# A change to a kernel

A Trainium2 kernel in raw Bass for eight cores. Each change is traced through the code before it is run; then its result is given, and at the end why.

## The inputs

The reference program's inputs, by name, type and shape, before any split over the cores:

~~~text
L0_attn_a_hidden_states: float32 [8, 4096, 1024]
L0_attn_a_Wq: float32 [1024, 1024]
L0_attn_a_Wk: float32 [1024, 1024]
L0_attn_a_Wv: float32 [1024, 1024]
L0_attn_a_Wo: float32 [1024, 1024]
L0_attn_b_maa_x: float32 [1024]
L0_attn_b_maa_w: float32 [1024]
L0_attn_b_maa_k: float32 [1024]
L0_attn_b_maa_v: float32 [1024]
L0_attn_b_maa_r: float32 [1024]
L0_attn_b_maa_g: float32 [1024]
L0_attn_b_maa_w1: float32 [1024, 160]
L0_attn_b_maa_w2: float32 [5, 32, 1024]
L0_attn_b_Wr: float32 [1024, 1024]
L0_attn_b_Wk: float32 [1024, 1024]
L0_attn_b_Wv: float32 [1024, 1024]
L0_attn_b_Wo: float32 [1024, 1024]
L0_attn_b_gate_w1: float32 [1024, 64]
L0_attn_b_gate_w2: float32 [64, 1024]
L0_attn_b_time_decay: float32 [1024]
L0_attn_b_decay_w1: float32 [1024, 64]
L0_attn_b_decay_w2: float32 [64, 1024]
L0_attn_b_u: float32 [16, 64]
L0_attn_b_ln_g: float32 [1024]
L0_attn_b_ln_b: float32 [1024]
L0_ffn_slot_init: float32 [64, 1024]
L0_ffn_w1: float32 [2048, 512]
L0_ffn_b1: float32 [512]
L0_ffn_w2: float32 [512, 64]
L0_ffn_b2: float32 [64]
L0_ffn_tau: float32 [1]
L0_ffn_Wih: float32 [3072, 1024]
L0_ffn_Whh: float32 [3072, 1024]
L0_ffn_bih: float32 [3072]
L0_ffn_bhh: float32 [3072]
L0_ffn_wq: float32 [1024, 256]
L0_ffn_bq: float32 [256]
L0_ffn_wk: float32 [1024, 256]
L0_ffn_bk: float32 [256]
L0_ffn_wv: float32 [1024, 1024]
L0_ffn_bv: float32 [1024]
L0_ffn_ln_g: float32 [1024]
L0_ffn_ln_b: float32 [1024]
L0_ffn_wvp: float32 [1024, 1024]
L0_ffn_bvp: float32 [1024]
L0_ffn_wo: float32 [1024, 1024]
L0_ffn_bo: float32 [1024]
~~~

## The kernel

This version passes the check below. Parts that the changes do not touch are left out, as marked.

~~~python
import contextlib
import itertools
import numpy as np
import ml_dtypes
import concourse.bass as bass
import concourse.mybir as mybir
from concourse.bass_utils import run_bass_kernel_spmd
F32 = mybir.dt.float32
BF16 = mybir.dt.bfloat16
AF = mybir.ActivationFunctionType
ALU = mybir.AluOpType
AX = mybir.AxisListType
BF = ml_dtypes.bfloat16
T, D, NH, HD = 4096, 1024, 16, 64
# ... lines 15 to 25 left out
def prep_host(inputs):
# ... lines 27 to 41 left out
    sh["fbihc"] = _halves(g["L0_ffn_bih"])
# ... lines 43 to 90 left out
    u16 = np.zeros((D, NH), np.float32)
    for h in range(NH):
        u16[h * HD:(h + 1) * HD, h] = u[h]
    sh["bU16"] = np.ascontiguousarray(u16.reshape(NDC, 128, NH))
# ... lines 95 to 116 left out
class Ctx:
# ... lines 118 to 128 left out
    def inc(self, instr, name, k=1):
        instr.then_inc(self.sem[name], k)
        self.c[name] += k
        return self.c[name]
    def wait(self, eng, name, v=None):
# ... lines 134 to 147 left out
        self.on("vector", f)
        return self.c["DV"]
    def gpsync(self):
        def f(gp):
# ... lines 152 to 158 stand in the diff
        tgt = base + 5
        self.c["BAR"] = tgt
        snap = {n: self.c[n] for n in dma_sems}
        dummy = self.dummy
        def body(eng, en):
# ... lines 164 to 170 stand in the diff
            eng.wait_ge(sem, tgt)
        for en in ("tensor", "vector", "scalar", "gpsimd", "sync"):
            self.on(en, lambda eng, en=en: body(eng, en))
class Ev:
    def __init__(self, ctx, name, keys, step=1):
# ... lines 176 to 179 left out
        self.keys = list(keys)
        base = ctx.c[name]
        self.at = {k: base + (i + 1) * step for i, k in enumerate(self.keys)}
        ctx.c[name] = base + len(self.keys) * step
        self.n = 0
    def inc(self, instr, key):
        assert self.keys[self.n] == key, (self.keys[self.n], key)
        self.n += 1
        instr.then_inc(self.sem, self.step)
    def wait_ge(self, eng, key):
        eng.wait_ge(self.sem, self.at[key])
    def closed(self):
        assert self.n == len(self.keys), (self.sem, self.n, len(self.keys))
class Ahead:
    def __init__(self, ctx, stack, slot, half):
        sb = lambda n, shp, dt: ctx.sb("n_" + n, shp, dt, stack=stack)
        self.w2 = sb("w2", (128, 4, 64), BF16)
# ... lines 197 to 209 left out
        self.w1a = w[:, 0:4096].rearrange("p (a o) -> p a o", o=512)
        self.w1b = w[:, 4096:8192].rearrange("p (a o) -> p a o", o=512)
        self.e = {k: Ev(ctx, "n_" + k, range(n), 16)
                  for k, n in (("s", 1), ("w2", 1), ("w1a", 1), ("w1b", 1), ("b", 4))}
        self.x = [Ev(ctx, f"n_x{i}", range(i, 8, 4), 16) for i in range(4)]
        self.v = Ev(ctx, "n_v", ["abs", "tau0", "tau", "stau", "b2"])
class Later:
    def __init__(self, ctx, slot, half):
        self.half = half
        w = slot[:].rearrange("p a b -> p (a b)")
        self.w1a = w[:, 0:4096].rearrange("p (a o) -> p a o", o=512)
        self.e = {"w1a": Ev(ctx, "n_2w1a", [0], 16)}
        self.x = [Ev(ctx, f"n_2x{i}", [4 + i], 16) for i in range(2)]
def build(nc, sh):
    es = contextlib.ExitStack()
    blk = None
    dram = {}
    x0 = nc.dram_tensor("x0", [T, D], F32, kind="ExternalInput").ap()
    for nm, arr in sh.items():
        dt = BF16 if arr.dtype == BF else F32
        dram[nm] = nc.dram_tensor(nm, list(arr.shape), dt, kind="ExternalInput").ap()
    out = nc.dram_tensor("out", [T, D], F32, kind="ExternalOutput").ap()
    x1d = nc.dram_tensor("x1d", [T, D], F32, kind="Internal").ap()
    x2d = nc.dram_tensor("x2d", [T, D], F32, kind="Internal").ap()
# ... lines 234 to 237 left out
    x3d = nc.dram_tensor("x3d", [T, D], F32, kind="Internal").ap()
    blk = es.enter_context(nc.Block())
    ctx = Ctx(nc, blk, es)
    ctx.dummy = None
# ... lines 242 to 245 left out
    xout = sb("xout", (128, BT, 1024), F32)
# ... lines 247 to 258 left out
    def load_consts():
        n = 4 * 16
        ctx.c["LDM"] += n
        def f(sync):
            for dst, src in ((maskA, "maskA"),
# ... lines 264 to 266 left out
                sync.dma_start(out=dst[:], in_=dram[src][:, :]).then_inc(
                    ctx.sem["LDM"], 16)
        return f
    def emit_attn_a(x_in, x_out, nx, consts):
# ... lines 271 to 281 left out
        rs = sb("ars", (128, 4), F32, stack=asc)
# ... lines 283 to 286 left out
        xr = [xout[:, 0, :], xout[:, 1, :]]
# ... lines 288 to 297 left out
        order = {s: i for i, s in enumerate(steps)}
# ... lines 299 to 343 left out
        e_w = {k: [Ev(ctx, f"gld{2 * i + h}", [0], 16) for h in range(2)]
               for i, k in enumerate("qkvo")}
        e_x = [Ev(ctx, f"x{i}", range(i, 32, 4), 16) for i in range(4)]
        e_xr = [Ev(ctx, f"xr{i}", range(i, 32, 2), 16) for i in range(2)]
        e_st = [Ev(ctx, f"st{i}", range(i, 32, 2), 16) for i in range(2)]
# ... lines 349 to 351 left out
        e_rs = Ev(ctx, "pool_LR", range(36))
# ... lines 353 to 497 left out
        def dve(v):
# ... lines 499 to 509 left out
            def norm(g):
                e_rs.wait_ge(v, g)
                e_nm.inc(v.tensor_scalar(htok[:, g % 4, :], xin[:, g % 4, :],
                                         mv[:, g % 4, 0:1], rs[:, g % 4:g % 4 + 1],
                                         ALU.subtract, ALU.mult), g)
            def evict(u):
                ps = psF[uidx[u] % 2]
                kind = u[0]
                if kind == "WO":
                    b, tt, h = u[1], u[2], u[3]
                    g = 4 * b + tt
                    if h == 0:
                        e_xr[g % 2].wait_ge(v, g)
                        if g >= 2:
                            e_st[g % 2].wait_ge(v, g - 2)
# ... lines 525 to 549 left out
                elif kind == "PS":
                    nx.v.inc(v.tensor_copy(staub[:], ps[:, 8:9]), "stau")
                    ins = v.tensor_scalar(nx.smb[:], ps[:, 0:8], 1.0 / 64, None,
                                          ALU.mult)
                elif kind == "PB":
                    nx.v.wait_ge(v, "stau")
                    nx.v.inc(v.tensor_tensor(
                        b2s[:], b2s[:], staub[:, 0:1].broadcast_to([128, 64]),
                        ALU.mult), "b2")
                    ins = v.tensor_tensor(b1p[:], ps[:, 0:4], nx.b1t[:], ALU.add)
                else:
                    ins = v.tensor_tensor(xo[g % 2][:, h * 512:(h + 1) * 512],
                                          ps[:], xr[g % 2][:, h * 512:(h + 1) * 512],
                                          ALU.add)
                e_fe.inc(ins, u)
            def mask(g):
# ... lines 566 to 571 left out
                e_mk.inc(v.tensor_tensor(d, d, mb, ALU.mult), g)
            def onorm(g, par):
# ... lines 574 to 580 left out
                e_on.inc(v.tensor_tensor(
                    Otok[b % 2][:, :, 64 * h:64 * h + 64], o[:, :, 0:64],
                    rz[:, par, :].unsqueeze(2).broadcast_to([128, 4, 64]),
                    ALU.mult), (g, par))
# ... lines 585 to 605 left out
            for s in steps:
                b, p, k = s
                g = 8 * b + p
                if s == (NBLK - 1, 0, 0):
                    nx.e["b"].wait_ge(v, 3)
                    nx.v.inc(v.scalar_tensor_tensor(
                        nx.tau[0:1, 1:2], nx.tau[0:1, 0:1], -1.0,
                        nx.tau[0:1, 0:1], ALU.mult, ALU.max), "abs")
# ... lines 614 to 636 left out
        def pool(gp):
# ... lines 638 to 641 left out
            def weight(g):
                for k, w, src, h in wts.get(g, []):
                    cs = slice(h * 512, (h + 1) * 512)
                    e_w[k][h].inc(gp.dma_start(
                        out=w[:, :, cs],
                        in_=dram[src][:, cs].rearrange("(dc p) o -> p dc o", p=128)),
# ... lines 648 to 652 left out
            for i, piece, g in work:
# ... lines 654 to 661 left out
                if g == 8:
                    nx.e["s"].inc(gp.dma_start(out=S0b[0:64, :], in_=dram["fslot"][:, :]), 0)
                    nx.e["w2"].inc(gp.dma_start(
                        out=nx.w2[:], in_=dram["fw2"].rearrange("(oc p) s -> p oc s", p=128)),
                        0)
                if g == 32:
                    e_fill.wait_ge(gp, ("Q", NBLK - 1, 7))
                    for key, dst in (("w1b", nx.w1b), ("w1a", nx.w1a)):
                        nx.e[key].inc(gp.dma_start(
                            out=dst, in_=dram["f" + key].rearrange(
                                "(dc p) o -> p dc o", p=128)), 0)
                e_mv.wait_ge(gp, g)
                e_ve.inc(gp.tensor_scalar(ve[:, g % 4:g % 4 + 1],
                                          mv[:, g % 4, 1:2], 1e-5, None, ALU.add), g)
                e_ve.wait_ge(gp, g)
# ... lines 677 to 682 stand in the diff
            def ldx(g):
                if g >= 4:
                    e_nm.wait_ge(s_, g - 4)
                if g < 32:
                    e_x[g % 4].inc(s_.dma_start(
                        out=xin[:, g % 4, :], in_=x_in[g * 128:(g + 1) * 128, :]), g)
                else:
                    nx.x[g % 4].inc(s_.dma_start(
                        out=xin[:, g % 4, :],
                        in_=x_out[(g - 32) * 128:(g - 31) * 128, :]), g - 32)
            def ldr(g):
                if g >= 2:
                    e_fe.wait_ge(s_, ("WO", (g - 2) // 4, (g - 2) % 4, 1))
                e_xr[g % 2].inc(s_.dma_start(out=xr[g % 2],
                                             in_=x_in[g * 128:(g + 1) * 128, :]), g)
            def st(g):
                e_fe.wait_ge(s_, ("WO", g // 4, g % 4, 1))
                e_st[g % 2].inc(s_.dma_start(out=x_out[g * 128:(g + 1) * 128, :],
# ... lines 701 to 708 left out
            consts(s_)
# ... lines 710 to 713 left out
            for i, (dst, src) in enumerate(((nx.b1t[:], dram["fb1"][:, :]),
# ... lines 715 to 717 left out
                nx.e["b"].inc(s_.dma_start(out=dst, in_=src), i)
# ... lines 719 to 726 left out
            for u in tail:
                if u[0] == "WO" and u[3] == 1:
                    g = 4 * u[1] + u[2]
# ... lines 730 to 737 stand in the diff
        blk.gpsimd(pool)
        blk.sync(sp)
        for e in ([e_bn, e_mv, e_ve, e_rs, e_nm, e_fill, e_fe, e_sc, e_ex, e_mk,
                   e_pv, e_rc, e_on] + e_x + e_xr + e_st
# ... lines 742 to 748 stand in the diff
        hfe = [hfeat, fsb("hf1", (128, NDC, BLK), BF16)]
        htok2 = fsb("htok2", (128, BT, 1024), BF16)
        xo2 = xout[:, 0:2, :].rearrange("p a b -> p (a b)").bitcast(BF16)
# ... lines 752 to 754 left out
        hts = ht4 + hts + xo4 if first else \
# ... lines 756 to 766 left out
        w2 = nx.w2 if first else fsb("w2", (128, 4, 64), BF16)
        Wx = [fsb(f"Wx{i}", (128, NDC, 1024), BF16) for i in range(3)]
        sT = nx.sT if first else fsb("sT", (128, 8, 64), BF16)
# ... lines 770 to 772 left out
        rs = fsb("rs", (128, 2), F32)
# ... lines 774 to 785 left out
        if first:
            bhb = xout[0:1, 2:4, :].rearrange("p a b -> p (a b)").bitcast(BF16)
            hst = [aT[:, 3072 - i * 1024:4096 - i * 1024].bitcast(F32)
# ... lines 789 to 798 left out
        w1a = w0[:, 0:4096].rearrange("p (a o) -> p a o", o=512)
# ... lines 800 to 815 left out
        def around(b):
# ... lines 817 to 819 left out
            return [
                ("GM", b, 0), ("LS", n[1]), ("LR", n[1]), ("TA", b - 1),
# ... lines 822 to 824 left out
                ("GM", b, 2), ("LS", n[2]), ("LR", n[2]), ("TB", b - 1),
                ("LT", n[1]),
                ("GM", b, 3), ("LS", n[3]), ("LN", n[2]), ("LR", n[3]),
                ("LN", n[3]),
                ("LT", n[2]), ("LS", m0), ("LR", m0),
# ... lines 830 to 834 left out
        order = []
        for b in range(-2, NBLK + 1):
            for t in around(b):
                lim = 32 if t[0] in ("LS", "LR", "LN", "LT", "SI") else NBLK
                if t[0] == "H" and not (first and 3 <= b <= 5):
                    continue
                if t[0] in ("LS", "LR", "LN") and t[1] < 4:
# ... lines 842 to 849 left out
        g_lr = ev("pool_LR", of("LR"))
        e_ve = ev("ve", of("LR") + ["mid"])
        e_bn = ev("bn", of("LS"))
        e_lg = ev("lg", of("TA"))
# ... lines 854 to 857 left out
        e_x = [ev(f"x{i}", range(i + (8 if first or i < 2 else 4), 32, 4), 16) for i in range(4)]
        if not first:
# ... lines 860 to 874 left out
            e_st = ev("st0", range(32), 16)
        wparts = {"1": 0 if first else 1, "qk": 2, "v": 1, "vp": 1, "o": 1}
        e_w = {k: ev(f"gld{i}", range(n), 16)
               for i, (k, n) in enumerate(wparts.items())}
# ... lines 879 to 881 left out
        if first:
# ... lines 883 to 885 left out
            e_hl = [ev(f"xr{i}", [i], 16) for i in range(2)]
# ... lines 887 to 895 left out
        mg = ev("mid_g", ["rs"])
# ... lines 897 to 900 left out
        if not first:
# ... lines 902 to 904 left out
        def pe(t):
            def tr(ps, src, n):
                for dc in range(NDC):
                    mm = t.transpose(ps[:, dc * n:(dc + 1) * n],
                                     src[:, dc * 128:(dc + 1) * 128],
                                     identb[0:n, 0:n])
                return mm
            for tok in order:
# ... lines 913 to 940 left out
                elif k == "GM":
                    b, oc = tok[1], tok[2]
                    i = gidx[tok]
                    if i >= 2:
                        u = fF[i - 2]
                        if u[0] == "H":
                            d_["H"].wait_ge(t, u)
# ... lines 948 to 959 stand in the diff
                                      hfe[b % 2][:, dc, :],
                                      start=(dc == 0), stop=(dc == NDC - 1))
                    p_["GM"].inc(mm, tok)
# ... lines 963 to 968 stand in the diff
                        for oc in range(4):
                            mm = t.matmul(psL[:, tt * 64:(tt + 1) * 64],
                                          Gf[:, oc, tt * 128:(tt + 1) * 128],
                                          w2[:, oc, :], start=(oc == 0),
# ... lines 973 to 1012 left out
            def tr4(ps, src):
                for c in range(4):
                    mm = t.transpose(ps[:, c * 128:(c + 1) * 128],
                                     src[:, c * 128:(c + 1) * 128], identb[:])
# ... lines 1017 to 1030 left out
            for i, key in ((0, "gr"), (2, "gn"), (1, "gz")):
                e_wih[i].wait_ge(t, 0)
                if key == "gz":
                    mvv.wait_ge(t, "gr")
                mp.inc(rows64(psF[i % 2] if i < 2 else psC[:, 512:1024], slots,
                              Wih[i]), key)
# ... lines 1037 to 1040 left out
            for j, key in ((0, "q"), (1, "k")):
# ... lines 1042 to 1047 left out
                mp.inc(mm, key)
# ... lines 1049 to 1083 left out
            if first:
# ... lines 1085 to 1096 left out
        def act(a):
# ... lines 1098 to 1136 left out
            if first:
                return
            for g in range(32):
                p2v.wait_ge(a, (g, 1))
                e_st.inc(a.dma_start(out=x_out[g * 128:(g + 1) * 128, :],
                                     in_=xs[g]), g)
        def dve(v):
            def vt(ins, key):
                mvv.inc(ins, key)
                mvv.wait_ge(v, key)
            for tok in order:
                k = tok[0]
                if k == "LS":
                    g = tok[1]
                    if g < (8 if first else 6):
# ... lines 1152 to 1159 left out
                elif k == "LN":
# ... lines 1161 to 1163 left out
                    g_lr.wait_ge(v, ("LR", g))
                    d_["LN"].inc(v.tensor_scalar(
                        hts[g % 12], xt[g % 4], mv[:, g % 2, 0:1],
                        rs[:, g % 2:g % 2 + 1], ALU.subtract, ALU.mult), tok)
                elif k == "TA":
# ... lines 1169 to 1172 left out
                    e_lg.inc(v.scalar_tensor_tensor(
                        lgt[:], psL[:, 0:256].rearrange("p (a s) -> p a s", s=64),
                        staub[:, 0:1], b2s[:].unsqueeze(1).broadcast_to([128, 4, 64]),
                        ALU.mult, ALU.add), tok)
                    e_lg.wait_ge(v, tok)
# ... lines 1178 to 1188 left out
                elif k == "TB":
# ... lines 1190 to 1192 left out
                    for tt in range(BT):
                        ins = v.scalar_tensor_tensor(
                            lgt[:, tt, :], mr[:, tt, :], -1.0e38, ex[:, tt, :],
                            ALU.is_lt, ALU.mult, accum_out=sm[:, tt:tt + 1])
# ... lines 1197 to 1200 left out
                    d_["TB"].inc(v.tensor_tensor(
                        alpha[:, 4 * b:4 * b + 4, :], lgt[:],
                        rc[:].unsqueeze(2).broadcast_to([128, 4, 64]), ALU.mult),
                        tok)
                elif k == "AT":
                    b = tok[1]
                    if first and b in (4, 6):
# ... lines 1208 to 1211 left out
                elif k == "H":
# ... lines 1213 to 1215 left out
                    if j < 2:
                        e_hl[j].wait_ge(v, j)
                        ins = v.tensor_tensor(hst[j], ps[:], hst[j], ALU.add)
                    else:
                        e_hs[0].wait_ge(v, 0)
                        ins = v.tensor_copy(hst[0], ps[:])
# ... lines 1222 to 1229 left out
            vt(v.tensor_scalar(sib, psC[:, 0:512], sst[:, 1:2], None, ALU.mult), "si")
# ... lines 1231 to 1239 left out
            vt(v.tensor_tensor(T1, Cr, Hn, ALU.mult), "rn")
# ... lines 1241 to 1247 left out
            vt(v.tensor_tensor(T2, Cz, T2, ALU.mult), "z*")
# ... lines 1249 to 1254 left out
            for j, key in ((0, "q"), (1, "k")):
                mp.wait_ge(v, key)
                mvv.inc(v.tensor_tensor(
# ... lines 1258 to 1260 left out
                    ALU.add), key)
# ... lines 1262 to 1265 left out
            vt(v.tensor_scalar(sst[0:64, 3:4], sst[0:64, 2:3], -0.0625, None,
                               ALU.mult), "nmax")
            ma.wait_ge(v, "exp")
            vt(v.reciprocal(sst[0:64, 5:6], sst[0:64, 4:5]), "arec")
            vt(v.tensor_scalar(at[:], ae[:].unsqueeze(1).broadcast_to([64, 2, 64]),
                               sst[0:64, 5:6], None, ALU.mult), "atb")
# ... lines 1272 to 1277 left out
            vt(v.scalar_tensor_tensor(sst[:, 7:8], sst[:, 6:7], sst[:, 6:7],
                                      sst[:, 7:8], ALU.mult, ALU.add), "ms")
            mp.wait_ge(v, "ms")
            vt(v.tensor_scalar(sst[:, 8:10], psE[:, 0:2], 0.5, None, ALU.mult), "mean")
            vt(v.scalar_tensor_tensor(sst[:, 10:11], sst[:, 8:9], sst[:, 8:9],
                                      sst[:, 9:10], ALU.mult, ALU.subtract), "nvar")
            mg.wait_ge(v, "rs")
            vt(v.tensor_scalar(T2, T1, sst[:, 8:9], rs[:, 0:1],
                               ALU.subtract, ALU.mult), "n")
            e_w["ln"].wait_ge(v, 1)
            vt(v.tensor_tensor(T1, T2, lng, ALU.mult), "g")
# ... lines 1289 to 1301 left out
            if first:
# ... lines 1303 to 1312 left out
        def pool(gp):
            gp.memset(mhalf[:], -0.5)
            def rows(src):
                return src.rearrange("(dc p) o -> p dc o", p=128)
            if not first:
                e_w["1"].inc(gp.dma_start(
# ... lines 1319 to 1324 stand in the diff
                        out=Wih[i][:],
                        in_=rows(dram["fWhhT"][:, i * 1024:(i + 1) * 1024])), 0)
            calls = [(e_w["v"], 0, wv_[:], nx.half["fwv"][:, :]),
                     (e_w["vp"], 0, wvp_[:], nx.half["fwvp"][:, :]),
                     (e_w["o"], 0, wo_[:], nx.half["fwo"][:, :])]
            if not first:
# ... lines 1331 to 1336 left out
            for tok in order:
                if tok[0] == "LR":
# ... lines 1339 to 1344 left out
                    g_lr.inc(gp.tensor_tensor(rs[:, g % 2:g % 2 + 1],
                                              ve[:, g % 2:g % 2 + 1], mhalf[:],
                                              ALU.pow), tok)
                    for e, n, dst, src in itertools.islice(calls, 1):
                        e.inc(gp.dma_start(out=dst, in_=rows(src)), n)
# ... lines 1350 to 1355 left out
            if first:
                for j, key, last in ((1, "k", "gr"), (2, "r", "gz"), (3, "o", "gz")):
                    mp.wait_ge(gp, last)
                    bw_pre[key].inc(gp.dma_start(
                        out=W[j][:], in_=rows(dram["bW" + key])), 0)
            mvv.wait_ge(gp, "nvar")
            e_ve.inc(gp.tensor_scalar(ve[:, 0:1], sst[:, 10:11], -1.0, 1e-5,
# ... lines 1363 to 1375 stand in the diff
            e_w["b"].inc(s_.dma_start(out=bq[:, 2:4], in_=dram["fbk"][:, :]), 1)
            e_w["b"].inc(s_.dma_start(out=bvp[:], in_=dram["fbvp"][:, :]), 2)
            def ldy(gs):
                for g in gs:
                    e_y[grp[g]].inc(s_.dma_start(
                        out=xs[g], in_=x_in[g * 128:(g + 1) * 128, :]), g)
            for tok in order:
                if tok[0] == "LN" and tok[1] + 4 < 32:
                    ldx(tok[1] + 4)
                    if not first and tok[1] == 27:
# ... lines 1386 to 1396 stand in the diff
            if first:
                e_hs[0].wait_ge(s_, 2)
                e_hs[1].wait_ge(s_, 1)
            p_["GM"].wait_ge(s_, ("GM", NBLK - 2, 3))
            if not first:
                p_["SI"].wait_ge(s_, ("SI", 23))
                ldy(groups[1])
            for i, (dst, src) in enumerate(((Cr, ghd[:, 0:512]),
                                            (Cz, ghd[:, 512:1024]),
                                            (Cn, dram["fbihc"][:, 1024:1536]),
                                            (Hn, ghd[:, 1024:1536]))):
                e_w["ca"].inc(s_.dma_start(out=dst, in_=src), i)
            p_["GM"].wait_ge(s_, ("GM", NBLK - 1, 3))
            for i, (dst, src) in enumerate(((S0f[0:64, :], dram["fslot"][:, 0:512]),
# ... lines 1411 to 1413 left out
                e_w["bc"].inc(s_.dma_start(out=dst, in_=src), i)
            for i, (dst, src) in enumerate(((lng, "flngc"), (lnb, "flnbc"))):
                e_w["ln"].inc(s_.dma_start(out=dst, in_=dram[src][:, :]), i)
            if not first:
# ... lines 1418 to 1421 left out
            if first:
                for g in range(2):
                    bw_pre["x"][g].inc(s_.dma_start(
                        out=xt[g], in_=x_in[g * 128:(g + 1) * 128, :]), g)
# ... lines 1426 to 1428 left out
            for key, n in (("gr", 5), ("gn", 6), ("gz", 7), ("k", 8), ("v", 9),
                           ("sv1", 10)):
                mp.wait_ge(s_, key)
                ldy(groups[n])
            e_st.wait_ge(s_, 31)
# ... lines 1434 to 1439 left out
    def emit_attn_b(x_in, x_mid, x_out, bw_pre, nx):
# ... lines 1441 to 1450 left out
        gw2, dw2 = gd2[0:64, :], gd2[64:128, :]
        gwo = bsb("gwo", (64, 1024), BF16)
        dw1 = bsb("dw1", (128, 8, 64), BF16)
        u16 = bsb("u16", (128, 8, 16), BF16)
# ... lines 1455 to 1477 left out
        S = bsb("S", (128, 8, 64), F32)
# ... lines 1479 to 1485 left out
        rs = bsb("rs", (128, 2), F32)
# ... lines 1487 to 1496 left out
        xr = [xin[:, 2, :], xin[:, 3, :]]
        ysq = xout[:, 0, :]
# ... lines 1499 to 1501 left out
        yg = htok[:, 2, :]
# ... lines 1503 to 1510 left out
        def around(n, eng):
            c = 2 * n
            return {
# ... lines 1514 to 1565 left out
                "pool": [
                    ("MX", n, 2, 0), ("MX", n, 2, 1), ("RS", c), ("SA", c + 1),
                    ("MX", n + 1, 0, 0), ("DV", c + 1), ("MX", n + 1, 0, 1),
                    ("MX", n + 1, 0, 2), ("MX", n + 1, 0, 3), ("RS", c + 1),
                    ("MX", n + 1, 1, 0), ("MX", n + 1, 1, 1), ("LR", c + 5),
                    ("MX", n + 1, 1, 2), ("MX", n + 1, 1, 3), ("AL", n + 1),
                    ("RK", c + 2), ("XX", n + 2), ("LR", c + 6), ("SA", c + 2),
# ... lines 1573 to 1579 left out
        by_tile = {"LT", "LS", "LR", "LN", "WO", "ST", "P2", "S2"}
        by_chunk = {"W", "Y", "SQ", "E", "SA", "SU", "SB", "RD", "RS", "YN", "G",
# ... lines 1582 to 1588 left out
        pool_k = ("LR", "XX", "MX", "AL", "RK", "DV", "SA", "RS")
        kinds_of = {"pe": pe_k, "act": act_k, "dve": dve_k, "pool": pool_k,
                    "sp": ("S2", "LN", "ST")}
        def listed(eng):
            order = []
            for n in range(-5, NB2 + 5):
                for t in around(n, eng):
                    lim = 32 if t[0] in by_tile or t[0] in by_chunk else NB2
                    if t[0] in ("LS", "LR", "LN"):
# ... lines 1598 to 1602 left out
        order = {e: listed(e) for e in kinds_of}
# ... lines 1604 to 1623 left out
        def mix_done(eng, n, pr):
            ts = [t for t in of("pool", "MX") if t[1:3] == (n, pr) and not hyb(t)]
            if ts:
                g_["MX"].wait_ge(eng, ts[-1])
# ... lines 1628 to 1642 left out
        def mm_free(eng, tok):
            i = mxi[tok]
            if i >= 2:
                u = mxs[i - 2]
                (d_ma if hyb(u) else g_["MX"]).wait_ge(eng, u)
# ... lines 1648 to 1653 left out
        g_ = {k: Ev(ctx, "pool_" + k, [t for t in of("pool", k)
# ... lines 1655 to 1657 left out
        e_rs = Ev(ctx, "b_rs", of("pool", "LR"))
# ... lines 1659 to 1662 left out
        e_st = [Ev(ctx, f"st{i}", range(i, 32, 2), 16) for i in range(2)]
        e_s2 = [Ev(ctx, f"s2_{i}", range(i, 32, 2), 16) for i in range(2)]
        wparts = {"mw1": 1, "mw2": 3, "dw": 2, "gw": 1, "u": 1}
        e_w = {k: Ev(ctx, f"gld{i}", range(n), 16)
               for i, (k, n) in enumerate(wparts.items())}
# ... lines 1668 to 1673 left out
        e_g2m = Ev(ctx, "b_g2m", ["mul"])
        e_g2v = Ev(ctx, "b_g2v", ["ev", "cp0", "cp1"])
        e_g2p = Ev(ctx, "b_g2p", ["tp", "mm0", "mm1"])
        e_lg = Ev(ctx, "wld3", range(3), 16)
# ... lines 1678 to 1706 left out
        def add_mix(eng, tok):
            n, pr, s = tok[1], tok[2], tok[3]
            mm = mm_[mxi[tok] % 2]
            if pr < 2:
                dst = mixb[:, 0:2, 2 * s:2 * s + 2, :] if pr == 0 else \
# ... lines 1712 to 1721 left out
        def pe(t):
            for tok in order["pe"]:
# ... lines 1724 to 1839 left out
                elif k == "D":
# ... lines 1841 to 1843 left out
                    g_["RK"].wait_ge(t, ("RK", tok[1]))
# ... lines 1845 to 1875 left out
                elif k == "Y":
# ... lines 1877 to 1881 left out
                    g_["DV"].wait_ge(t, ("DV", q))
# ... lines 1883 to 1930 left out
                if tok == GATE:
                    e_g2m.wait_ge(t, "mul")
# ... lines 1933 to 1948 left out
        def act(a):
            e_w["sm"].wait_ge(a, 1)
            for tok in order["act"]:
# ... lines 1952 to 1956 left out
                if k == "LT":
                    n, c = tok[1] // 2, tok[1] % 2
                    if c == 0 and n >= 1:
                        g_["XX"].wait_ge(a, ("XX", n - 1))
# ... lines 1961 to 1965 left out
                    src = bank(tok)[:].bitcast(BF16).rearrange(
                        "p (a q) -> p a q", q=128)
                    if c == 1:
                        a.activation(hfx[(n + 1) % 2][:, :, 0:1],
                                     src[:, :, 127:128], AF.Identity)
                    ins = a.activation(hf[n % 2][:, :, c * 128:(c + 1) * 128],
                                       src, AF.Identity)
                elif k == "XA":
                    n = tok[1]
                    g_["XX"].wait_ge(a, ("XX", n))
# ... lines 1976 to 1988 left out
                elif k == "LN":
# ... lines 1990 to 1995 left out
                    g_["LR"].wait_ge(a, ("LR", g))
                    dst, x = (htk[g % 2], xi[g % 2]) if g < 32 else \
                        (ha[g - 32], xa[g - 32])
                    ins = a.activation(dst, x, AF.Identity,
                                       bias=nm[:, g % 2:g % 2 + 1],
                                       scale=rs[:, g % 2:g % 2 + 1])
# ... lines 2002 to 2033 left out
                elif k in ("K", "R"):
                    n, o2 = tok[1], tok[2]
                    dst = kf if k == "K" else rf
                    if o2 == 0 and n > 0:
                        d_["MU"].wait_ge(a, ("MU", 2 * n - 1))
                        g_["RK"].wait_ge(a, ("RK", 2 * n - 1))
                        a_["RB"].wait_ge(a, ("RB", 2 * n - 1))
                    p_[k].wait_ge(a, tok)
                    ins = a.activation(
                        dst[:, 2 * o2:2 * o2 + 2, :],
# ... lines 2044 to 2057 left out
                elif k == "EX":
# ... lines 2059 to 2064 left out
                    if part == 0:
                        g_["AL"].wait_ge(a, ("AL", q // 2))
# ... lines 2067 to 2071 left out
                    else:
                        o0 = 4 * (part - 2)
                        if part == 3:
                            if q >= 2:
                                g_["SA"].wait_ge(a, ("SA", q - 2))
# ... lines 2077 to 2092 left out
                elif k == "SQ":
# ... lines 2094 to 2097 left out
                    ins = a.activation(ysq, psY[:].rearrange("p a b -> p (a b)"),
# ... lines 2099 to 2107 left out
        def dve(v):
            ysv = ysq.rearrange("p (a b j) -> p a b j", a=2, j=64)
            def centre(dc):
                x = xr[dc % 2]
# ... lines 2112 to 2117 left out
                e_cv.inc(v.scalar_tensor_tensor(
                    Wv[:, dc, :].rearrange("p (h j) -> p h j", j=64),
                    gn[:].unsqueeze(2).broadcast_to([128, 16, 64]), -1.0 / 64,
                    x3, ALU.mult, ALU.add), dc)
            for tok in order["dve"]:
# ... lines 2123 to 2126 left out
                if tok == ("XXX", 0):
# ... lines 2128 to 2133 left out
                    v.memset(cib[:, 0:1], 0.0)
                    m3 = m01[:].rearrange("p (a t) -> p a t", t=128)
                    v.memset(m3[:, :, 1:128], 1.0)
                    v.memset(m3[:, :, 0:1], 0.0)
# ... lines 2138 to 2143 stand in the diff
                    g, h = tok[1], tok[2]
                    if h == 0:
                        e_x[g % 2].wait_ge(v, g)
                    p_["P2"].wait_ge(v, tok)
# ... lines 2148 to 2167 left out
                elif k == "MX":
                    n, pr, s = tok[1], tok[2], tok[3]
                    mm = mm_[mxi[tok] % 2]
                    if hyb(tok):
                        a_["MX"].wait_ge(v, tok)
                        src = mm[:]
                    else:
                        mm_free(v, tok)
                        p_["MX"].wait_ge(v, tok)
                        src = pbank(tok)[:].rearrange("p a q -> p (a q)")
                    if pr < 2:
                        m4 = mm[:].rearrange("p (a q) -> p a q", a=2)
                        ins = v.tensor_tensor(
                            m4, src.rearrange("p (a q) -> p a q", a=2),
                            xx[:, 2 * s:2 * s + 2, :].rearrange(
                                "p a q -> p (a q)").unsqueeze(1).broadcast_to(
                                [128, 2, 512]), ALU.mult)
                    else:
                        ins = v.tensor_tensor(
                            mm[:], src, xx[:, 4 * s:4 * s + 4, :].rearrange(
                                "p a q -> p (a q)"), ALU.mult)
# ... lines 2189 to 2195 left out
                elif k == "PW":
# ... lines 2197 to 2200 left out
                    ins = v.tensor_tensor_scan(
                        cib[:, 1 + o2 * 512:1 + (o2 + 1) * 512], m01[:],
                        bank(tok)[:], 0.0, ALU.mult, ALU.add)
                elif k == "MU":
# ... lines 2205 to 2214 left out
                    v.tensor_tensor(khf[:], ksl, res[2][:], ALU.mult)
                    v.scalar_tensor_tensor(kbase[:, :, c, :], res[1][:],
                                           3.73324200e32, ksl, ALU.min, ALU.mult)
                    ins = v.tensor_tensor(rbase[:, :, c, 1:128], rsl[:, :, 1:128],
                                          res[0][:, :, 1:128], ALU.mult)
                elif k == "D":
                    q = tok[1]
                    if q >= 2:
                        g_["DV"].wait_ge(v, ("DV", q - 2))
                    p_["D"].wait_ge(v, tok)
                    ins = v.tensor_copy(dsb[:, q % 2, :], bank(tok)[:, 0:16])
                elif k == "W":
                    q, hh = tok[1], tok[2]
                    if hyb(tok):
                        a_["W"].wait_ge(v, tok)
                        src = Pb[:, hh, :, :, :]
                    else:
# ... lines 2232 to 2234 left out
                        src = pbank(tok)[:].rearrange("p a (j t) -> p a j t", t=128)
                    ins = v.tensor_tensor(
                        Pb[:, hh, :, :, :], src,
                        maskB[:, :].unsqueeze(1).unsqueeze(1).broadcast_to(
                            [128, 2, 4, 128]), ALU.mult)
                elif k == "SU":
                    q = tok[1]
                    g_["SA"].wait_ge(v, ("SA", q))
# ... lines 2243 to 2246 left out
                elif k == "RD":
                    q = tok[1]
                    if q > 0:
                        g_["RS"].wait_ge(v, ("RS", q - 1))
                    a_["SQ"].wait_ge(v, ("SQ", q))
                    ins = v.reduce_sum(gn[:].unsqueeze(2),
                                       ysq.rearrange("p (h j) -> p h j", j=64), AX.X)
                elif k == "YN":
                    q = tok[1]
                    g_["RS"].wait_ge(v, ("RS", q))
                    ins = v.tensor_tensor(
                        ysq.rearrange("p (h j) -> p h j", j=64),
                        psY[:].rearrange("p a (h j) -> p (a h) j", j=64),
                        rstd[:].unsqueeze(2).broadcast_to([128, 16, 64]), ALU.mult)
                elif k == "G":
# ... lines 2262 to 2267 left out
                    ins = v.tensor_tensor(
                        yg.rearrange("p (a b j) -> p a b j", b=2, j=64)[:, :, par, :],
                        ysv[:, par, :, :],
                        bank(tok)[:].rearrange("p (a j) -> p a j", j=64), ALU.mult)
                else:
# ... lines 2273 to 2276 left out
                    x = xr[q % 2][:, h * 512:(h + 1) * 512]
                    ins = v.tensor_tensor(x, bank(tok)[:], x, ALU.add)
                d_[k].inc(ins, tok)
                if tok == GATE:
# ... lines 2281 to 2284 left out
                    for h in range(2):
                        e_g2p.wait_ge(v, f"mm{h}")
                        e_g2v.inc(v.tensor_copy(gwo[:, h * 512:(h + 1) * 512],
# ... lines 2288 to 2294 stand in the diff
                    ("mw2", mw2[0][:], dram["bmw2a"][:, :]),
# ... lines 2296 to 2307 stand in the diff
                        out=nx.w1a, in_=dram["fw1a"].rearrange(
                            "(dc p) o -> p dc o", p=128)), 0)
                if k == "LR":
# ... lines 2311 to 2318 left out
                    e_rs.inc(gp.tensor_tensor(rs[:, g % 2:g % 2 + 1],
                                              ve[:, g % 2:g % 2 + 1],
                                              mhalf[:, 0:1], ALU.pow), tok)
                    e_rs.wait_ge(gp, tok)
                    ins = gp.tensor_scalar(nm[:, g % 2:g % 2 + 1],
                                           mv[:, g % 2, 0:1],
                                           rs[:, g % 2:g % 2 + 1], -1.0,
                                           ALU.mult, ALU.mult)
# ... lines 2327 to 2337 stand in the diff
                    a_["LT"].wait_ge(gp, ("LT", 2 * n + 1))
                    h = hfx[n % 2]
                    ins = gp.tensor_tensor(xx[:], h[:, :, 0:BL], h[:, :, 1:BL + 1],
# ... lines 2341 to 2349 left out
                elif k == "AL":
# ... lines 2351 to 2354 left out
                    last = cib[:, 1:8 * BL + 1].rearrange(
                        "p (a b t) -> p a b t", b=2, t=128)[:, :, :, 127]
                    ins = gp.tensor_scalar(ALb[:], last, -1.0, None, ALU.mult)
                elif k == "RK":
# ... lines 2359 to 2364 left out
                    ins = gp.tensor_tensor(rk[:], rf[:, :, c * 128:(c + 1) * 128],
                                           kf[:, :, c * 128:(c + 1) * 128], ALU.mult)
                elif k == "DV":
# ... lines 2368 to 2375 left out
                    ins = gp.tensor_tensor(
# ... lines 2377 to 2379 left out
                        dsb[:, c, :].rearrange("p (a b) -> p b a", b=2).unsqueeze(
                            3).broadcast_to([128, 2, 8, 64]), ALU.mult)
                elif k == "SA":
# ... lines 2383 to 2386 left out
                    ins = gp.tensor_tensor(
                        S[:], S[:], alx[:, :, q % 2:q % 2 + 1].broadcast_to(
                            [128, 8, 64]), ALU.mult)
                else:
                    d_["RD"].wait_ge(gp, ("RD", tok[1]))
                    e_gv.inc(gp.tensor_scalar(gv[:], gn[:], 6.4e-4, None,
                                              ALU.add), tok)
                    e_gv.wait_ge(gp, tok)
                    ins = gp.tensor_tensor(
# ... lines 2396 to 2401 stand in the diff
                    p_["V"].wait_ge(s_, ("V", NB2 - 1, 1, 1))
                    p_["GW"].wait_ge(s_, ("GW", NB2 - 1))
                    p_["R"].wait_ge(s_, ("R", NB2 - 1, 3))
# ... lines 2405 to 2407 left out
                if g >= 32:
                    e_x[g % 2].inc(s_.dma_start(
                        out=xa[g - 32], in_=x_out[(g - 32) * 128:(g - 31) * 128, :]), g)
                    return
                e_x[g % 2].inc(s_.dma_start(out=xi[g % 2],
                                            in_=x_in[g * 128:(g + 1) * 128, :]), g)
# ... lines 2414 to 2417 left out
            def ldr(g):
                if g >= 2:
                    e_st[g % 2].wait_ge(s_, g - 2)
                e_s2[g % 2].wait_ge(s_, g)
                e_xr[g % 2].inc(s_.dma_start(out=xr[g % 2],
# ... lines 2423 to 2425 left out
            e_lg.inc(s_.dma_start(out=ysq[0:64, :], in_=dram["bgw2"][:, :]), 0)
            e_lg.inc(s_.dma_start(out=xr[0][0:64, :], in_=dram["blng"][:, :]), 1)
            e_lg.inc(s_.dma_start(out=xr[1][0:64, :], in_=dram["blnb"][:, :]), 2)
# ... lines 2429 to 2432 left out
            e_g2m.wait_ge(s_, "mul")
            for dc in range(8):
                if dc >= 2:
                    e_cv.wait_ge(s_, dc - 2)
                e_wv[dc % 2].inc(s_.dma_start(
                    out=xr[dc % 2], in_=dram["bWv"][dc * 128:(dc + 1) * 128, :]), dc)
# ... lines 2439 to 2441 left out
            for tok in order["sp"]:
# ... lines 2443 to 2446 left out
                elif tok[0] == "ST":
                    g = tok[1]
                    d_["WO"].wait_ge(s_, ("WO", g, 1))
                    e_st[g % 2].inc(s_.dma_start(
                        out=x_out[g * 128:(g + 1) * 128, :], in_=xr[g % 2]), g)
                    if g + 2 < 32:
                        ldr(g + 2)
                    if g == 28:
                        ldx(34)
                        ldx(35)
                        for i in range(2):
                            a_["LN"].wait_ge(s_, ("LN", 32 + i))
# ... lines 2459 to 2487 stand in the diff
    sh, xs = prep_host(inputs)
    nc = bass.Bass("TRN2", target_bir_lowering=False)
    nc, ctx = build(nc, sh)
    in_maps = [dict(sh, x0=xs[i]) for i in range(8)]
# ... lines 2492 to 2494 left out
~~~

## The check

Each version is built for the chip and then run in the instruction-level simulator with its race detector on. The run must end, and the outputs must be finite and agree with the reference within bounds. A version can fail by a data race, a semaphore race, a deadlock, NaN or inf, wrong values, a read of memory that it has not written, or a refusal by the build. The simulator fills memory that was never written with NaN and refuses most reads of bytes that still belong to an earlier tile.

## Change 1, to the kernel above

~~~diff
--- before.py
+++ after.py
@@ -152,7 +152,7 @@
             self.inc(gp.engine_nop(), "GP")
         self.on("gpsimd", f)
         return self.c["GP"]
-    def barrier(self):
+    def barrier(self, last=False):
         sem = self.sem["BAR"]
         dma_sems = ["LDM"]
         base = self.c["BAR"]
@@ -164,7 +164,7 @@
             for n in dma_sems:
                 if snap[n]:
                     eng.wait_ge(self.sem[n], snap[n])
-            if en == "sync":
+            if en == "sync" or en == "gpsimd" and not last:
                 eng.sem_inc(sem, 1)
             else:
                 eng.drain().then_inc(sem, 1)
@@ -677,6 +677,7 @@
                 e_rs.inc(gp.tensor_tensor(rs[:, g % 4:g % 4 + 1],
                                           ve[:, g % 4:g % 4 + 1], mhalf[:],
                                           ALU.pow), g)
+            e_rs.wait_ge(gp, 35)
             for nm in nx.half:
                 nx.h[nm].wait_ge(gp, nx.h[nm].keys[-1])
         def sp(s_):
@@ -730,8 +731,6 @@
                     st(g)
                     if g + 2 < 32:
                         ldr(g + 2)
-            for i in range(2):
-                e_st[i].wait_ge(s_, 30 + i)
         blk.tensor(pe)
         blk.scalar(act)
         blk.vector(dve)
@@ -742,7 +741,8 @@
                   + [e for es_ in e_w.values() for e in es_]):
             e.closed()
         asc.close()
-    def emit_ffn(x_in, x_out, tag, first, bw_pre=None, nx=None):
+        return e_st
+    def emit_ffn(x_in, x_out, tag, first, stored, bw_pre=None, nx=None):
         fsc = contextlib.ExitStack()
         fsb = lambda n, shp, dt: ctx.sb(tag + n, shp, dt, stack=fsc)
         ev = lambda n, keys, step=1: Ev(ctx, n, keys, step)
@@ -948,12 +948,8 @@
                         else:
                             a_["GM"].wait_ge(t, u)
                     if oc == 0:
-                        if b == 0 and first:
+                        if b == 0:
                             nx.e["w1a"].wait_ge(t, 0)
-                            nx.e["w2"].wait_ge(t, 0)
-                        elif b == 0:
-                            nx.e["w1a"].wait_ge(t, 0)
-                            e_w["1"].wait_ge(t, 0)
                         a_["LT"].wait_ge(t, ("LT", 4 * b + 3))
                     for dc in range(NDC):
                         mm = t.matmul(psF[i % 2][:], w1a[:, dc, oc * 128:(oc + 1) * 128],
@@ -963,6 +959,8 @@
                 elif k == "LM":
                     b = tok[1]
                     a_["GM"].wait_ge(t, ("GM", b, 3))
+                    if b == 0:
+                        (nx.e["w2"] if first else e_w["1"]).wait_ge(t, 0)
                     if b > 0:
                         d_["TA"].wait_ge(t, ("TA", b - 1))
                     for tt in range(BT):
@@ -1319,6 +1317,8 @@
                     out=w2[:],
                     in_=dram["fw2"].rearrange("(oc p) s -> p oc s", p=128)), 0)
             else:
+                for i in range(2):
+                    stored[i].wait_ge(gp, 30 + i)
                 e_0["bh"].inc(gp.dma_start(out=bhb[:, 0:3072], in_=dram["fbhh"][:, :]), 0)
                 for i in range(3):
                     e_whh[i].inc(gp.dma_start(
@@ -1363,13 +1363,20 @@
                                       ALU.mult, ALU.add), "mid")
             e_ve.wait_ge(gp, "mid")
             mg.inc(gp.tensor_tensor(rs[:, 0:1], ve[:, 0:1], mhalf[:], ALU.pow), "rs")
+            mg.wait_ge(gp, "rs")
         def sp(s_):
             def ldx(g):
                 if g >= 8:
                     d_["LN"].wait_ge(s_, ("LN", g - 4))
+                if g in ((30, 31) if first else (6, 7)):
+                    stored[g % 2].wait_ge(s_, 30 + g % 2)
                 e_x[g % 4].inc(s_.dma_start(out=xt[g % 4],
                                             in_=x_in[g * 128:(g + 1) * 128, :]), g)
-            if not first:
+            if first:
+                for i in range(2):
+                    e_hl[i].inc(s_.dma_start(
+                        out=hst[i], in_=dram["fbihc"][:, i * 512:(i + 1) * 512]), i)
+            else:
                 for g in (6, 7):
                     ldx(g)
             e_w["b"].inc(s_.dma_start(out=bq[:, 0:2], in_=dram["fbq"][:, :]), 0)
@@ -1386,11 +1393,6 @@
                         ldy(groups[0])
                 elif tok[0] == "H":
                     j = hs_i[tok]
-                    if j == 0:
-                        for i in range(2):
-                            e_hl[i].inc(s_.dma_start(
-                                out=hst[i],
-                                in_=dram["fbihc"][:, i * 512:(i + 1) * 512]), i)
                     d_["H"].wait_ge(s_, tok)
                     e_hs[j % 2].inc(s_.dma_start(
                         out=ghd[:, j * 512:(j + 1) * 512], in_=hst[j % 2]), j)
@@ -2138,6 +2140,10 @@
                     e_ini.inc(v.engine_nop(), "dve")
                     e_ini.wait_ge(v, "dve")
                     e_w["sm"].wait_ge(v, 1)
+                    e_lg.wait_ge(v, 2)
+                    v.tensor_tensor(gw2, ysq[0:64, :], xr[0][0:64, :], ALU.mult)
+                    e_g2m.inc(v.tensor_tensor(yg[0:64, :], ysq[0:64, :],
+                                              xr[1][0:64, :], ALU.mult), "mul")
                 if k not in dve_k:
                     continue
                 if k == "P2":
@@ -2288,7 +2294,7 @@
                                                psY[0:64, 1, :]), f"cp{h}")
         def pool(gp):
             gp.memset(mhalf[:], -0.5)
-            for key, dst, src in (
+            consts = [
                     ("mw1", mw1[:], dram["bmw1"].rearrange("(dc p) o -> p dc o", p=128)),
                     ("dw", dw1[:], dram["bdw1"].rearrange("(dc p) o -> p dc o", p=128)),
                     ("dw", dw2, dram["bdw2"][:, :]),
@@ -2296,12 +2302,18 @@
                     ("mw2", mw2[1][:], dram["bmw2b"][:, :]),
                     ("mw2", mw2[2][:], dram["bmw2c"][:, :]),
                     ("gw", gw1[:], dram["bgw1"].rearrange("(dc p) o -> p dc o", p=128)),
-                    ("u", u16[:], dram["bU16"].rearrange("a p h -> p a h"))):
-                e_w[key].inc(gp.dma_start(out=dst, in_=src), e_w[key].keys[e_w[key].n])
+                    ("u", u16[:], dram["bU16"].rearrange("a p h -> p a h"))]
+            def load(some):
+                for key, dst, src in some:
+                    e_w[key].inc(gp.dma_start(out=dst, in_=src),
+                                 e_w[key].keys[e_w[key].n])
+            load(consts[:1])
             for tok in order["pool"]:
                 k = tok[0]
                 if k not in pool_k:
                     continue
+                if tok == ("XX", 0):
+                    load(consts[1:])
                 if tok == ("RS", 30):
                     p_["V"].wait_ge(gp, ("V", NB2 - 1, 1, 1))
                     nx.e["w1a"].inc(gp.dma_start(
@@ -2327,11 +2339,6 @@
                 elif k == "XX":
                     n = tok[1]
                     if n == 0:
-                        e_lg.wait_ge(gp, 2)
-                        gp.tensor_tensor(gw2, ysq[0:64, :], xr[0][0:64, :],
-                                         ALU.mult)
-                        e_g2m.inc(gp.tensor_tensor(yg[0:64, :], ysq[0:64, :],
-                                                   xr[1][0:64, :], ALU.mult), "mul")
                         e_ini.wait_ge(gp, "dve")
                     else:
                         d_["MX"].wait_ge(gp, ("MX", n - 1, 2, 1))
@@ -2396,6 +2403,8 @@
                         rstd[:], gv[:], mhalf[:, 0:1].broadcast_to([128, 16]),
                         ALU.pow)
                 g_[k].inc(ins, tok)
+            g_["RS"].wait_ge(gp, ("RS", 31))
+            g_["LR"].wait_ge(gp, ("LR", 35))
         def sp(s_):
             def ldx(g):
                 if g >= 34:
@@ -2459,29 +2468,28 @@
                             nx.x[i].inc(s_.dma_start(
                                 out=xi[i],
                                 in_=x_out[(4 + i) * 128:(5 + i) * 128, :]), 4 + i)
-            for i in range(2):
-                e_st[i].wait_ge(s_, 30 + i)
         blk.tensor(pe)
         blk.scalar(act)
         blk.vector(dve)
         blk.gpsimd(pool)
         blk.sync(sp)
         bsc.close()
+        return e_st
     consts = load_consts()
     nsc = contextlib.ExitStack()
     nx = Ahead(ctx, nsc, W[0], half)
-    emit_attn_a(x0, x1d, nx, consts)
+    stored = emit_attn_a(x0, x1d, nx, consts)
     ctx.barrier()
     bw_pre = {k: Ev(ctx, "bw" + k, range(1), 16) for k in "kro"}
     bw_pre["x"] = [Ev(ctx, f"b_x{i}", range(i, 36, 2), 16) for i in range(2)]
-    emit_ffn(x1d, None, "f1_", True, bw_pre, nx)
+    emit_ffn(x1d, None, "f1_", True, stored, bw_pre, nx)
     nsc.close()
     ctx.barrier()
     nx2 = Later(ctx, W[0], half)
-    emit_attn_b(x1d, x2d, x3d, bw_pre, nx2)
+    stored = emit_attn_b(x1d, x2d, x3d, bw_pre, nx2)
     ctx.barrier()
-    emit_ffn(x3d, out, "f2_", False, None, nx2)
-    ctx.barrier()
+    emit_ffn(x3d, out, "f2_", False, stored, None, nx2)
+    ctx.barrier(last=True)
     es.close()
     return nc, ctx
 def kernel(**inputs):
~~~

### Trace

1. Hunks in order.
- `barrier(last=False)`: gpsimd signals BAR by `sem_inc` instead of `drain()`, except at the last barrier.
- attn_a pool: adds `e_rs.wait_ge(gp, 35)`.
- attn_a sp: loses the waits on stores 30 and 31, and `e_st` is returned as `stored`.
- ffn pe: the w2 wait moves from GM to LM.
- ffn pool: `first` waits on `stored` before the `bhb` DMA; `mg.wait_ge` closes the pool.
- ffn sp: `stored` waits at tiles 30/31 (first) or 6/7 (second); the `hst` loads move to the queue's head.
- attn_b dve: takes over the two multiplies into `gw2` and `yg`; the pool loses them.
- attn_b pool: mw1 is loaded first, the other constants at ("XX", 0); final waits on RS 31 and LR 35.
- attn_b sp: loses its final store waits. The call sites carry `stored`.

2. Barrier without a Pool drain. The Trainium skill's PSUM page says a sequencer increment can fire while engine work is in flight, so every pool body must end behind completions. In attn_a, `e_rs` has `range(36)`, so key 35 is the last `pow`; `e_ve.wait_ge(gp, g)` precedes it. Each Q7 core runs its share in order, and an instruction completes only when all eight cores have finished, so 35 done means earlier Pool computation is done. In ffn the last operation is `mg.inc(gp.tensor_tensor(rs[:, 0:1]...), "rs")`, followed by its own wait. In attn_b all kinds go through `g_[k].inc`; the last instruction should be an RS or an LR. Is every key real? RS goes to chunk 31 (`lim = 32` for by_chunk). LR reaches 35 by the code's tiles 32..35: `ldx(35)` exists, `bw_pre["x"]` spans `range(i, 36, 2)`, and ffn skips LS/LR/LN below 4, whose results must then come from attn_b. MX, SA, DV, AL and RK sit before the last RS in order. The computations are covered. The last barrier still drains.

3. Stores 30 and 31 of attn_a now cross the barrier. Which bytes do they read? `xr` is xout slots 0 and 1; the definition of `xo` is left out, and slots 2 and 3 are what remains and what the new wait guards. In ffn1, `bhb = xout[0:1, 2:4, :]` is written by a gp DMA, now behind `stored[0].wait_ge(gp, 30)` and `stored[1].wait_ge(gp, 31)`. `xo2` covers slots 0:2: 2*1024*4 = 8192 bytes, four bf16 tiles, which fits the name `xo4`; it touches only `xr`. Stores 28 and 29 are known complete, since vector does `e_st[g % 2].wait_ge(v, g - 2)` at g = 30 and 31 before the barrier.

4. The DRAM side in ffn1: x1d rows of tiles 30 and 31. sp's `ldx` begins at tile 8 (LN 4) and reaches 30 at LN 26; there `stored[0].wait_ge(s_, 30)` comes before the DMA, and for 31 `stored[1]` with key 31. Tiles 8..29 belong to waited stores. bw_pre reloads 0 and 1. attn_b's reads of x1d follow the next barrier, which sp reaches after those waits. Closed for first, middle and last tiles.

5. Attn_b to ffn2. Stores read `xr = [xin[:, 2, :], xin[:, 3, :]]`. In ffn2 `e_x` for i = 2, 3 starts at 6 and 7, `ldx(6)` and `ldx(7)` being issued first. The definition of `xt` is left out; if slots 2 and 3 are xin's, 6 waits store 30 (xr[0]) and 7 waits store 31 (xr[1]), the matching halves. x3d tiles 30 and 31 load later on the same sp queue, after both waits. `ldr(30)` waited store 28 and `ldr(31)` store 29, so 8..29 are landed.

6. Can other increments meet the `stored` waits? `st0` is reused: attn_b's `e_st[0]` and ffn2's `e_st = ev("st0", range(32), 16)`. For ffn1 the gp and sp waits both precede the barrier before attn_b's stores. For ffn2, ACT's store of g = 0 waits `p2v`, which needs phase two, hence LS/LN of tile 6, hence `ldx(6)`, which sits behind the wait. `st1` has no ffn2 event printed. Store g and g+2 of one parity are separated by completion waits. No ambiguous count remains.

7. The w2 wait. `w2[:, oc, :]` is read in LM; at b = 0 the wait on `nx.e["w2"]` or `e_w["1"]` now comes on the same PE queue before the first LM matmul. GM reads w1a, still waited for at b = 0, and `Later.e` has the "w1a" key. No other printed reader of w2 exists.

8. `hst` hoisted. `hst[0] = aT[:, 3072:4096]`, `hst[1] = aT[:, 2048:3072]`. Who uses those columns earlier in ffn1? AT writes blocks of 512: b = 4 begins at 2048 and b = 6 at 3072, exactly the two blocks for which `if first and b in (4, 6)` has a special case. So nothing in the phase writes there before H. The definition of aT is left out, so an alias cannot be excluded. Previous-phase computation ends at the barrier; the xout stores can cross it. `e_hl` runs on xr0 and xr1, all of whose attn_a counts were waited by vector. DVE still does `e_hl[j].wait_ge(v, j)` before the add.

9. The multiplies on vector. Inputs are `ysq[0:64]` and `xr[0][0:64]`, both SBUF fp32 from partition 0, the same quadrant; outputs `gw2 = gd2[0:64, :]` and `yg` begin at partition 0. Legal, and the quadrant hang does not apply. `e_lg.wait_ge(v, 2)` covers all three DMAs. The increment is on the second multiply; the DVE queue is FIFO, so `gw2` precedes it. sp waits "mul" before overwriting xr, PE waits it at GATE. ysq's next writer, ACT's SQ, lies behind PE work.

10. Does a cycle arise? sp issues the e_lg loads before its token loop and before `e_g2m.wait_ge(s_, "mul")`, so DVE at ("XXX", 0) waits on sp work with no printed dependence on DVE. After that, sp issues bWv, and `centre` consumes it on DVE. If `centre` ran before ("XXX", 0), DVE would block itself. Its call sites are left out. The marker stands ahead of XX 0's products, as `e_ini` there is needed by the pool's XX 0, and the setup memsets share the block; an early `centre` would be odd. Open only in unseen lines.

11. Pool constants. `load(consts[:1])` issues mw1; the rest comes at ("XX", 0) before that token's `e_ini` and LT waits. Earlier pool tokens are LRs only, since mixes of n < 0 are filtered. LR needs LS, which needs prefetched x tiles. PE could block only on constants used after XX 0's products. Keys go by `keys[n]`: dw 0, 1; mw2 0, 1, 2, in list order. `dw2` is partitions 64:128, apart from DVE's `gw2`. `consts` is local to that function. XX 0 still waits `e_ini` "dve"; it no longer reads ysq or xr.

12. Weighing. Each removed wait has a replacement ahead of the first reuse printed. The riskiest new access is the ffn1 DMA into `bhb` over the source of stores 30 and 31, closed by `stored[i].wait_ge(gp, 30 + i)`. Residual risk is a DVE self-wait through `centre` or an alias of aT in unprinted lines. The forecast is a pass.

Verdict before the run: it passes the check (chance of passing: 80 in 100).

### Result

The version passed the check. It also gave the right result on a Trainium2 chip.

## Why change 1 passed

A near version failed with a data race:

~~~text
RaceCondition: Single-core race (core 0)
WRITE(xout) without proper synchronization with prior op READ(xout) that updates st0 to 256, but this WRITE only waited on st0 >= 240. Both are SDMA packets (numbered per (queue, engine) ring, over the whole run, in the order their producers registered them): prior is packets on HWDGE queue of SP (qSPDynamicHW) engines 0,1,2,3,4,5,6,7,8,9,10,11,12,13,14,15 (#111 on engine 0); current is packets on SWDGE queue 0 (qPoolDynamic) engines 0,1,2,3,4,5,6,7,8,9,10,11,12,13,14,15 (#60 on engine 0): different DMA queues, and nothing but a waited semaphore orders packets across queues. Remedy: wait the e [cut]
[cut]
~~~

From that version to this one:

~~~diff
--- before.py
+++ after.py
@@ -1318,4 +1318,6 @@
                     in_=dram["fw2"].rearrange("(oc p) s -> p oc s", p=128)), 0)
             else:
+                for i in range(2):
+                    stored[i].wait_ge(gp, 30 + i)
                 e_0["bh"].inc(gp.dma_start(out=bhb[:, 0:3072], in_=dram["fbhh"][:, :]), 0)
                 for i in range(3):
@@ -1367,6 +1369,6 @@
                 if g >= 8:
                     d_["LN"].wait_ge(s_, ("LN", g - 4))
-                if g >= 30:
-                    stored[g % 2].wait_ge(s_, g)
+                if g in ((30, 31) if first else (6, 7)):
+                    stored[g % 2].wait_ge(s_, 30 + g % 2)
                 e_x[g % 4].inc(s_.dma_start(out=xt[g % 4],
                                             in_=x_in[g * 128:(g + 1) * 128, :]), g)
~~~

The easiest place to break was the dropped end-of-phase wait on stores 30 and 31. The even `e_st` event has 16 keys at 16 each: store 28 brings st0 to 240, store 30 to 256. Vector's `e_st[g % 2].wait_ge(v, g - 2)` stops at 240, and without a wait the barrier carries store 30, still reading xout, into the next phase. There Pool writes `bhb = xout[0:1, 2:4, :]`.

The passing version puts `stored[i].wait_ge(gp, 30 + i)` before that DMA. The near version lacks it, and its message names exactly this: a Pool-queue WRITE(xout) that waited only for st0 >= 240, against an SP-queue READ that ends at 256. The message names no line, but this wait is the only difference on the Pool queue and the only one that changes the first FFN, and `bhb` is the only target of a printed Pool DMA behind it that is shown as a view of xout. Before the change, `e_st[i].wait_ge(s_, 30 + i)` ahead of the barrier protected it.

The deciding rule comes from the message, and the DMA page agrees: only a waited full count orders packets across queues.

The other differing line covers the second FFN. There `ldx(6)` and `ldx(7)` likely refill the `xr` halves of `xin`, where the near version waited only from tile 30. That difference was not run separately.

The trace in hindsight. The forecast was right. Step 3 decided it: the `bhb` write behind both `stored` waits.

Step 3 placed `xo` in xout slots 2 and 3 without its definition; the near message, an xout read against an xout write, makes that likely. Step 5's identity of `xt` slots 2 and 3 also rested on left-out lines, as did step 8 on `aT`, step 10 on `centre` and step 11 on the earlier Pool tokens. The pass settles the doubts of steps 8 and 10 for the checker: no race through `aT` and no self-wait through `centre` was met. The chip run separately gave the right result.

To carry over. When a phase-end wait on output DMAs is dropped, recount which stores earlier waits already cover, then find on every queue, the stores' own included, the first write to the bytes that the remaining stores read and the first read of the rows that they write, and check that each comes behind a wait for their full count.
